# A change to a kernel

A Trainium2 kernel in raw Bass. Each change is traced through the code before it is run; then its result is given, and at the end why.

## The inputs

From the reference program:

~~~python
kernel_name = 'mk_adaln_attn_ffn_d2_seqx_r8_344e35'
~~~

The reference program's inputs, by name, type and shape:

~~~text
x: float32 [8, 128, 128]
cond_1024: float32 [8, 128]
L0_cond_router_W: float32 [256, 8]
L0_cond_router_bias: float32 [8]
L0_cond_w1: float32 [128, 256]
L0_cond_w3: float32 [128, 256]
L0_cond_w2: float32 [256, 128]
L0_cond_W1e: float32 [8, 128, 128]
L0_cond_W2e: float32 [8, 128, 128]
L0_attn_Win_f: float32 [512, 128]
L0_attn_convw_f: float32 [256, 4]
L0_attn_convb_f: float32 [256]
L0_attn_Wx_f: float32 [72, 256]
L0_attn_Wdt_f: float32 [256, 8]
L0_attn_bdt_f: float32 [256]
L0_attn_Alog_f: float32 [256, 32]
L0_attn_Dp_f: float32 [256]
L0_attn_Wout_f: float32 [128, 256]
L0_attn_ln_g_f: float32 [128]
L0_attn_ln_b_f: float32 [128]
L0_attn_Win_b: float32 [512, 128]
L0_attn_convw_b: float32 [256, 4]
L0_attn_convb_b: float32 [256]
L0_attn_Wx_b: float32 [72, 256]
L0_attn_Wdt_b: float32 [256, 8]
L0_attn_bdt_b: float32 [256]
L0_attn_Alog_b: float32 [256, 32]
L0_attn_Dp_b: float32 [256]
L0_attn_Wout_b: float32 [128, 256]
L0_attn_ln_g_b: float32 [128]
L0_attn_ln_b_b: float32 [128]
L0_attn_Wfuse: float32 [128, 256]
L0_attn_bfuse: float32 [128]
L0_cond2_Wx: float32 [128, 128]
L0_cond2_Wh: float32 [128, 128]
L0_cond2_b: float32 [128]
L0_ffn_weight: float32 [128, 128]
L1_cond_Wx: float32 [128, 512]
L1_cond_Wh: float32 [128, 512]
L1_cond_b: float32 [512]
L1_attn_Wr: float32 [128, 128]
L1_attn_Wk: float32 [128, 128]
L1_attn_Wv: float32 [128, 128]
L1_attn_Wo: float32 [128, 128]
L1_attn_decay: float32 [128]
L1_attn_ln_w: float32 [128]
L1_cond2_W1: float32 [128, 128]
L1_cond2_b1: float32 [128]
L1_cond2_W2: float32 [128, 128]
L1_cond2_b2: float32 [128]
L1_ffn_Wr: float32 [128, 8]
L1_ffn_router_bias: float32 [8]
L1_ffn_Wg: float32 [4, 128, 64]
L1_ffn_Wu: float32 [4, 128, 64]
L1_ffn_Wd: float32 [4, 64, 128]
L1_ffn_conv_w: float32 [4, 1, 128]
L1_ffn_conv_b: float32 [128]
~~~

## The kernel

This version passes the check below. Parts that the changes do not touch are left out, as marked.

~~~python
from contextlib import ExitStack
import concourse.bass as bass
from concourse import mybir
F32 = mybir.dt.float32
BF16 = mybir.dt.bfloat16
F16 = mybir.dt.float16
U32 = mybir.dt.uint32
ALU = mybir.AluOpType
ACT = mybir.ActivationFunctionType
AX_X = mybir.AxisListType.X
B, T, D = 8, 128, 128
N = B * T
HALF = N // 2
HB = B // 2
DI, NS, DC, DR = 256, 32, 4, 8
HS, E = 256, 8
G4 = 4
CH = 8
NCH = T // CH
CHB = CH * B
PT = 16
PW, PIECES = PT * B, T // PT
QUIET, TURNS = 2, 11
BD = 3 * NS + DR
SLOTS = 32
LIFT = 2.0 ** 14
LN2 = 0.6931471805599453
FAR = 1.0e24
def columns(parts):
    at, place = 0, {}
    for name, width in parts:
        place[name] = (at, at + width)
        at += width
    return place, at
MAMBA = [("WinuT", DI), ("WinzT", DI), ("taps", DC * DI), ("WxBD", 2 * BD), ("WxC", 2 * 3 * NS), ("WdtP", DI),
# ... lines 36 to 43 left out
CONF, WF = columns([("iota8", E), ("ident", 128), ("mean", 128), ("iotat", T), ("gate_lift", 1)])
CONB, WB = columns([("identb", 128), ("pick8", E * 128), ("less_mid", 3 * NS), ("less_lo", 3 * NS), ("pick46", 128), ("gate_rows", G4 * CHB),
                    ("pickpair", 256), ("pick32", NS * 128)])
def build(nc, pack0, pack1, conf, conb, out):
    ctx = ExitStack()
    with ctx:
        scopes = [ctx]
        def sb(name, shape, dt=F32):
            return scopes[-1].enter_context(nc.sbuf_tensor(name, shape, dt))
        def sem(name):
            return ctx.enter_context(nc.semaphore(name))
        p0 = sb("p0", [128, W0])
        p1 = sb("p1", [128, W1])
        cf = sb("cf", [128, WF])
        cb = sb("cb", [128, WB], BF16)
        PS = ctx.enter_context(nc.psum_tensor("PS", [128, 8, 512], F32))
        def w(name):
            for src, place in ((p0, PACK0), (p1, PACK1), (cf, CONF), (cb, CONB)):
                if name in place:
                    a, b = place[name]
                    return src[:, a:b]
            raise KeyError(name)
# ... lines 66 to 70 left out
        PADT = DC - 1 + T
        uin = [sb("uin_f", [128, B, PADT]), sb("uin_r", [128, B, PADT])]
        lnout = [sb("ln_fwd", [128, HALF]), sb("ln_bwd", [128, HALF])]
# ... lines 74 to 94 left out
        WfG = sb("WfG", [128, 2, D])
        bF = sb("bF", [128, 1])
        class Router:
# ... lines 98 to 119 left out
            def act(self, eng, bank):
                eng.wait_ge(self.logits, 1)
                eng.activation(self.s[:, :, :], PS[:, bank, 0:8 * E].rearrange("p (t e) -> p t e", e=E),
                               ACT.Sigmoid).then_inc(self.scored, 1)
            def dve(self, eng, bias, bank, multiply, consts):
                done = [0]
                def after(ins):
                    done[0] += 1
                    ins.then_inc(self.step, 1)
                    eng.wait_ge(self.step, done[0])
# ... lines 130 to 132 left out
                for t in range(8):
                    done[0] += 1
                    eng.max(self.top[:, t, :], self.sel[:, t, :]).then_inc(self.step, 1)
                eng.wait_ge(self.step, done[0])
                for t in range(8):
# ... lines 138 to 170 left out
            def pe_turn(self, eng, bank):
                n = 1 + 8 + 8 + 7 + (5 if self.guarded else 0) + 1 + 4
                eng.wait_ge(self.step, n)
                turned = PS[0:3 * E, bank, :].bitcast(BF16)
                for t in range(8):
                    mm = eng.transpose(turned[:, t * 128:(t + 1) * 128], self.parts[:, t, :], w("identb"))
                mm.then_inc(self.turned, 1)
        loads = ("tokens", "routing", "shared", "experts", "consts", "weights", "picks")
        loaded = {name: sem("loaded_" + name) for name in loads}
# ... lines 180 to 203 left out
        uc = sb("uc", [128, 2, 2, HALF])
        sz = sb("sz", [128, 2, 2, HALF])
        dt_ = sb("dt", [128, 2, 2, HALF])
        dtu = sb("dtu", [128, 2, 2, HALF])
# ... lines 208 to 211 left out
        spv = sb("spv", [128, 2, HALF])
        spe = sb("spe", [128, 2, HALF])
        spl = sb("spl", [128, 2, HALF])
        spq = sb("spq", [128, 2, HALF])
# ... lines 216 to 219 left out
        YB, CB, BB, AB, XB = (0, 1), (2, 3), 4, (5, 6), 7
# ... lines 221 to 224 left out
        k_yz, k_o, k_sq, k_cen, k_var, k_sd, k_rstd, k_n, k_fuse, k_x1 = (
            sem("back_" + n) for n in ("yz", "o", "sq", "cen", "var", "sd", "rstd", "n", "fuse", "x1"))
        def seqs(ap):
            return ap.rearrange("p (b t) -> p b t", t=T)
        def col(name, d, i):
            a = PACK1[name + "_" + "fb"[d]][0] + i
            return p1[:, a:a + 1]
        def pos(eng, s, v):
            if v > 0:
                eng.wait_ge(s, v)
        def turn_bank(cf, m):
            if cf != 0:
                return PS[:, XB, :]
            return PS[:, 1 if m in (4, 5, 6, 7, 10, 17, 18, 19, 20, 22) else 0, :]
        def side_pe(eng, m, cb, cf):
            X = turn_bank(cf, m)
            if cf is not None:
                th, d = divmod(cf, 2)
                tag = "fb"[d]
                if m < 2 * DC:
                    h, k = divmod(m, DC)
                    if m == 0 and cf == 0:
                        eng.wait_ge(m_in, 1)
                        eng.wait_ge(r0.scored, 1)
                        eng.wait_ge(prep_pool, POOL_FRONT)
                    elif m == 0:
                        eng.wait_ge(f_spv, 2 * cf)
                        pos(eng, k_rstd, 2 * (cf - 2))
                        pos(eng, k_x1, (cf - 2) // 2)
                        eng.wait_ge(m_rev if d else m_in, th + 1)
                        eng.wait_ge(m_in, 2)
                    elif k == 0 and cf == 0:
                        eng.wait_ge(prep_act, PREP_ACTS)
                    elif k == 0:
                        eng.wait_ge(f_v, 2 * cf + 1)
                    mm = eng.matmul(X, w("taps_" + tag)[:, k * DI + h * 128:k * DI + (h + 1) * 128],
                                    uin[d][:, th * HB:(th + 1) * HB, k:k + T], start=(k == 0), stop=(k == DC - 1))
                    if k == DC - 1:
                        mm.then_inc(f_u, 1)
                elif m in (8, 10):
                    h = (m - 8) // 2
                    if cf == 0:
                        eng.wait_ge(f_v, h + 1)
                    elif h:
                        eng.wait_ge(f_z, 2 * cf + 1)
                    else:
                        eng.wait_ge(f_v, 2 * cf + 2)
                    eng.matmul(X, w("WinzT_" + tag)[:, h * 128:(h + 1) * 128],
                               uin[d][:, th * HB:(th + 1) * HB, DC - 1:], start=True, stop=True).then_inc(f_zp, 1)
                elif m in (13, 14, 17, 18):
                    which, h = (0, m - 13) if m < 15 else (1, m - 17)
                    name, width = (("WxBD_", BD), ("WxC_", 3 * NS))[which]
                    if m == 13:
                        eng.wait_ge(f_uc, 2 * cf + 2)
                        eng.wait_ge(f_z, 2 * cf + (2 if cf else 1))
                    elif m == 17:
                        if cf:
                            eng.wait_ge(f_part, 6 * cf + 3)
                        else:
                            eng.wait_ge(f_z, 2)
                    mm = eng.matmul(X[0:width, :], w(name + tag)[:, h * width:(h + 1) * width], uc[:, cf % 2, h, :],
                                    start=(h == 0), stop=(h == 1), skip_group_check=True)
                    if h:
                        mm.then_inc(f_bc, 1)
                elif m in (15, 16, 19, 20):
                    which, i = (0, m - 15) if m < 17 else (1, m - 19)
                    eng.wait_ge(f_part, 6 * cf + copies(cf, which, i))
                    if m == 15:
                        eng.wait_ge(f_dtr, cf + 1)
                    eng.matmul(X[0:96, :], w(("less_mid", "less_lo")[i])[0:96, :], bc3[:, cf % 2, which, :],
                               start=False, stop=True, skip_group_check=True).then_inc(f_sub, 1)
                elif m in (21, 22):
                    h = m - 21
                    if h == 0 or cf == 0:
                        eng.wait_ge(f_part, 6 * cf + 6)
                    else:
                        eng.wait_ge(f_spv, 2 * cf + 1)
                    eng.matmul(X, w("WdtP_" + tag)[0:BD, h * 128:(h + 1) * 128], dtr[:, :], start=True,
                               stop=True).then_inc(f_dtp, 1)
            if cb is not None:
                if m in (25, 26):
                    h = m - 25
                    if h == 0:
                        eng.wait_ge(k_yz, 2 * cb + 2)
                        eng.wait_ge(prep_pool, POOL_BACK)
                        if cf is not None:
                            eng.wait_ge(f_spv, 2 * cf + 2)
                        else:
                            eng.wait_ge(f_spv, 8)
                            eng.wait_ge(k_rstd, 2 * cb)
                            eng.wait_ge(k_x1, cb // 2)
                    mm = eng.matmul(X, WoC[:, cb % 2, h, :], yz[:, h, :], start=(h == 0), stop=(h == 1))
                    if h:
                        mm.then_inc(k_o, 1)
                elif m == 27:
                    eng.wait_ge(k_sq, cb + 1)
                    eng.wait_ge(k_cen, cb + 1)
                    eng.matmul(X, meanw, sq[:, :], start=True, stop=True).then_inc(k_var, 1)
                elif m == 31 and cb % 2 == 1:
                    eng.wait_ge(k_n, cb + 1)
                    for i in range(2):
                        mm = eng.matmul(X, WfG[:, i, :], lnout[i][:, :], start=(i == 0), stop=(i == 1))
                    mm.then_inc(k_fuse, 1)
        def copies(cf, which, i):
            return 2 * i + which + 1 if cf == 0 else 3 * which + i + 1
        def side_act(eng, m, cb, cf):
            X = turn_bank(cf, m)
            if cf is not None:
                d, par = cf % 2, cf % 2
                if m in (3, 7):
                    h = (m - 3) // 4
                    eng.wait_ge(f_u, 2 * cf + h + 1)
                    pos(eng, f_z, 2 * cf - 1 + h)
                    eng.activation(th_[:, h, :], X, ACT.Tanh, scale=0.5, bias=cbh[:, d, h:h + 1]).then_inc(f_th, 1)
                    eng.activation(vu[:, h, :], X, ACT.Identity, bias=col("convb", d, h)).then_inc(f_v, 1)
                elif m in (8, 10):
                    h = (m - 8) // 2
                    eng.wait_ge(f_zp, 2 * cf + h + 1)
                    eng.wait_ge(f_uc, 2 * cf + h + 1)
                    eng.activation(th_[:, h, :], X, ACT.Tanh, scale=0.5).then_inc(f_tz, 1)
                elif m in (14, 18):
                    which = (m - 14) // 4
                    eng.wait_ge(f_bc, 2 * cf + which + 1)
                    if which == 0:
                        pos(eng, f_dtp, 2 * cf)
                        eng.activation(dtr[:, :], X[0:BD, :], ACT.Copy).then_inc(f_dtr, 1)
                    eng.activation(bc3[:, par, which, :], X[0:96, :], ACT.Copy).then_inc(f_part, 1)
                elif m in (15, 16, 19, 20):
                    which, i = (0, m - 15) if m < 17 else (1, m - 19)
                    subs = 2 * i + which + 1 if cf == 0 else 2 * which + i + 1
                    eng.wait_ge(f_sub, 4 * cf + subs)
                    eng.activation(bc3[:, par, which, :], X[0:96, :], ACT.Copy).then_inc(f_part, 1)
                elif m in (21, 22):
                    h = m - 21
                    eng.wait_ge(f_dtp, 2 * cf + h + 1)
                    pos(eng, f_dt, 2 * cf)
                    eng.activation(spv[:, h, :], X, ACT.Identity, bias=col("bdt", d, h)).then_inc(f_spv, 1)
                elif m == 23:
                    eng.wait_ge(f_spv, 2 * cf + 2)
                    for h in range(2):
                        eng.activation(spl[:, h, :], spv[:, h, :], ACT.Abs).then_inc(f_abs, 1)
                elif m == 24:
                    eng.wait_ge(f_abs, 2 * cf + 2)
                    for h in range(2):
                        eng.activation(spe[:, h, :], spl[:, h, :], ACT.Exp, scale=-1.0).then_inc(f_e, 1)
            if m == 25:
                eng.preload_act_table_set("natural_log_exp_and_others")
            if cf is not None and m in (25, 26):
                h = m - 25
                eng.wait_ge(f_e, 2 * cf + 2)
                eng.activation(spl[:, h, :], spe[:, h, :], ACT.Ln, bias=eps[:, 2:3]).then_inc(f_ln, 1)
            if cb is not None:
                if m == 26:
                    eng.wait_ge(k_o, cb + 1)
                    pos(eng, k_n, cb)
                    eng.activation(sq[:, :], X, ACT.Square).then_inc(k_sq, 1)
                    eng.activation(cen[:, :], X, ACT.Copy).then_inc(k_cen, 1)
                elif m == 27:
                    eng.wait_ge(k_var, cb + 1)
                    eng.activation(sd[:, :], X, ACT.Ln, bias=eps[:, 0:1]).then_inc(k_rstd, 1)
                elif m == 28:
                    eng.wait_ge(k_rstd, 2 * cb + 1)
                    eng.activation(sd[:, :], sd[:, :], ACT.Exp, scale=-0.5).then_inc(k_rstd, 1)
        def side_dve(eng, m, cb, cf):
            if cf is not None:
                par = cf % 2
                h = m % 2
                if m in (4, 8):
                    h = (m - 4) // 4
                    eng.wait_ge(f_th, 2 * cf + h + 1)
                    eng.wait_ge(f_v, 2 * cf + h + 1)
                    eng.scalar_tensor_tensor(uc[:, par, h, :], th_[:, h, :], 1.0, vu[:, h, :], ALU.add, ALU.mult)\
                       .then_inc(f_uc, 1)
                elif m in (9, 11):
                    h = (m - 9) // 2
                    eng.wait_ge(f_tz, 2 * cf + h + 1)
                    eng.scalar_tensor_tensor(sz[:, par, h, :], th_[:, h, :], 1.0, turn_bank(cf, m - 1), ALU.add,
                                             ALU.mult).then_inc(f_z, 1)
                elif m in (24, 25):
                    eng.wait_ge(f_e, 2 * cf + h + 1)
                    eng.tensor_scalar(spq[:, h, :], spe[:, h, :], 1.0, None, ALU.add).then_inc(f_q, 1)
                    eng.wait_ge(f_q, 6 * cf + 2 * h + 1)
                    eng.scalar_tensor_tensor(spq[:, h, :], spq[:, h, :], 1.0, spe[:, h, :], ALU.subtract,
                                             ALU.subtract).then_inc(f_q, 1)
                elif m == 26:
                    softplus_end(eng, cf, 0)
                elif m == 27:
                    dt_u(eng, cf, 0)
                    softplus_end(eng, cf, 1)
                elif m == 28:
                    dt_u(eng, cf, 1)
                elif m == 29:
                    eng.wait_ge(f_dtu, 2 * cf + 2)
                    eng.memset(dt_[:, par, :, :].rearrange("p h (b t) -> p h b t", t=T)[:, :, :, 0:1], FAR)\
                       .then_inc(f_far, 1)
            if cb is not None:
                d, th = cb % 2, cb // 2
                if m == 30:
                    eng.wait_ge(k_rstd, 2 * cb + 2)
                    dst = seqs(lnout[d][:, :])
                    eng.tensor_tensor(dst[:, :, ::-1] if d else dst, seqs(cen[:, :]), seqs(sd[:, :]), ALU.mult)\
                       .then_inc(k_n, 1)
                elif m == 31 and d == 1:
                    eng.wait_ge(k_fuse, th + 1)
                    dst = x1[:, :].rearrange("p (t b) -> p b t", b=B)[:, th * HB:(th + 1) * HB, :]
                    eng.scalar_tensor_tensor(dst, seqs(PS[:, XB, :]), bF[:, 0:1],
                                             seqs(xT[:, th * HALF:(th + 1) * HALF]), ALU.add, ALU.add)\
                       .then_inc(k_x1, 1)
        def softplus_end(eng, cf, h):
            eng.wait_ge(f_ln, 2 * cf + h + 1)
            eng.scalar_tensor_tensor(spl[:, h, :], spv[:, h, :], 0.0, spl[:, h, :], ALU.max, ALU.add)\
               .then_inc(f_q, 1)
            eng.wait_ge(f_q, 6 * cf + 5 + h)
            eng.tensor_tensor(dt_[:, cf % 2, h, :], spl[:, h, :], spq[:, h, :], ALU.subtract).then_inc(f_dt, 1)
        def dt_u(eng, cf, h):
            eng.wait_ge(f_dt, 2 * cf + h + 1)
            eng.scalar_tensor_tensor(dtu[:, cf % 2, h, :], uc[:, cf % 2, h, :], 0.5, dt_[:, cf % 2, h, :], ALU.mult,
                                     ALU.mult).then_inc(f_dtu, 1)
        units = [(th, "shared", m) for th in range(2) for m in range(2)]
        units += [(th, "expert", e) for th in range(2) for e in range(E)]
        PREP = 9
        POOL_FRONT = 2 * 7 + 2
        POOL_BACK = POOL_FRONT + 2 * 3
        PREP_ACTS = 11
# ... lines 449 to 454 left out
        first = {th: min(j for j, u in enumerate(units) if u[0] == th) for th in range(2)}
        last = {th: max(j for j, u in enumerate(units) if u[0] == th) for th in range(2)}
        SIDE_FROM = last[0] + 2
        PER_UNIT = 5
        ORDER = [*range(15), 17, 18, 15, 19, 16, 20, *range(21, SLOTS)]
        def moe_side(side, eng, j):
            lo = (j - SIDE_FROM) * PER_UNIT
            hi = lo + PER_UNIT if j < len(units) - 1 else SLOTS
            if j >= SIDE_FROM:
                for m in ORDER[lo:hi]:
                    side(eng, m, None, 0)
        def load_inputs(eng):
            def load(dst, src, place, a, b, name):
                lo, hi = place[a][0], place[b][1]
                eng.dma_start(dst[:, lo:hi], src[:, lo:hi]).then_inc(loaded[name], 16)
            load(p0, pack0, PACK0, "xT", "rbias", "tokens")
            load(cb, conb, CONB, "identb", "less_lo", "routing")
            load(p0, pack0, PACK0, "w1", "w2", "shared")
            load(cf, conf, CONF, "iota8", "gate_lift", "consts")
            load(p0, pack0, PACK0, "W1e", "W2e", "experts")
            load(p1, pack1, PACK1, "WinuT_f", "fcb", "weights")
            load(cb, conb, CONB, "pick46", "pick32", "picks")
            for name in loads:
                eng.wait_ge(loaded[name], 16)
        def moe_pool(eng):
# ... lines 480 to 483 left out
            for d in range(2):
                eng.memset(uin[d][:, :, 0:DC - 1], 0.0).then_inc(pads, 1)
            eng.memset(keep[:, :], 1.0).then_inc(pads, 1)
            eng.wait_ge(pads, 7)
            eng.memset(keep[:, :].rearrange("p (b t) -> p b t", t=PT)[:, :, 0:1], 0.0).then_inc(pads, 1)
            n = 0
            def did(ins):
                nonlocal n
                n += 1
                ins.then_inc(prep_pool, 1)
            def after(ins):
                did(ins)
                eng.wait_ge(prep_pool, n)
# ... lines 497 to 516 left out
            for th in range(2):
                if th:
                    L = 3 * D
# ... lines 520 to 539 left out
                eng.tensor_copy(uin[1][:, th * HB:(th + 1) * HB, DC - 1:],
                                uin[0][:, th * HB:(th + 1) * HB, :DC - 2:-1]).then_inc(m_rev, 1)
        def moe_pe(eng):
            eng.wait_ge(pads, 1)
# ... lines 544 to 546 left out
            for t in range(8):
                mm = eng.matmul(PS[:, 0, t * E:(t + 1) * E], xT[:, t * 128:(t + 1) * 128], w("RWx"),
                                start=False, stop=True, skip_group_check=True)
            mm.then_inc(r0.logits, 1)
            def accumulate(j):
                th, kind, i = units[j]
                wt = w("w2" if kind == "shared" else "W2e")[:, i * 128:(i + 1) * 128]
                eng.wait_ge(m_mul, j + 1)
                eng.matmul(PS[:, 6 + th, :], wt, mS[:, j % 2, :], start=(j == first[th]),
                           stop=(j == last[th]), skip_group_check=True).then_inc(m_acc, 1)
            def prepare(j):
                if j == PREP:
# ... lines 559 to 562 left out
                    for i in range(2):
                        mm = eng.matmul(PS[:, 1, 16:17], w("WfT")[:, i * 128:(i + 1) * 128], col("ln_b", i, 0),
                                        start=(i == 0), stop=(i == 1), skip_group_check=True)
                    mm.then_inc(prep_pe, 1)
                elif j == PREP + 2:
                    eng.wait_ge(prep_dve, 2)
# ... lines 569 to 601 left out
        def moe_act(eng):
            def prepare(j):
                if j == PREP:
# ... lines 605 to 609 left out
                    for d, tag in enumerate("fb"):
                        eng.activation(Aneg[:, d, :], w("Alog_" + tag), ACT.Exp).then_inc(prep_act, 1)
                    eng.wait_ge(prep_dve, 1)
                    eng.activation(ldec[:, :], sgd[:, :], ACT.Ln).then_inc(prep_act, 1)
# ... lines 614 to 632 left out
            for j, (th, kind, i) in enumerate(units):
# ... lines 634 to 636 left out
                eng.activation(mG[:, j % 2, :], PS[:, 2 + j % 2, :],
                               ACT.Silu if kind == "shared" else ACT.Gelu).then_inc(m_act, 1)
                prepare(j)
                moe_side(side_act, eng, j)
        def moe_dve(eng):
            def multiply(j):
                eng.wait_ge(m_act, j + 1)
                eng.wait_ge(m_b, j + 1)
                if j >= 2:
                    eng.wait_ge(m_acc, j - 1)
                eng.tensor_tensor(mS[:, j % 2, :], mG[:, j % 2, :], PS[:, 4 + j % 2, :], ALU.mult)\
                   .then_inc(m_mul, 1)
            n = 0
            def did(ins):
                nonlocal n
                n += 1
                ins.then_inc(prep_dve, 1)
            def after(ins):
                did(ins)
                eng.wait_ge(prep_dve, n)
# ... lines 657 to 670 left out
            def prepare_gate():
                eng.wait_ge(prep_act, 8)
                eng.scalar_tensor_tensor(c2h[:, :], c2t[:, :], 1.0, c2v[:, :], ALU.add, ALU.mult)\
                   .then_inc(prep_c2h, 1)
            def prepare_rest():
                eng.wait_ge(prep_act, 11)
                did(eng.tensor_scalar(g1[:, :], gate[:, :], 0.5, 1.5, ALU.mult, ALU.add))
                after(eng.tensor_scalar(qscale[:, :], qscale[:, :], 1e-5, None, ALU.max))
                did(eng.tensor_scalar(qthr[:, 0:1], qscale[:, :], 0.5, None, ALU.mult))
                after(eng.tensor_scalar(qthr[:, 1:2], qscale[:, :], -0.5, None, ALU.mult))
                did(eng.tensor_scalar(wq[:, :], w("WqT"), qthr[:, 0:1], qscale[:, 0:1], ALU.is_gt, ALU.mult))
                after(eng.tensor_scalar(qneg[:, :], w("WqT"), qthr[:, 1:2], qscale[:, 0:1], ALU.is_lt, ALU.mult))
                did(eng.tensor_tensor(wq[:, :], wq[:, :], qneg[:, :], ALU.subtract))
            def done(th):
                eng.wait_ge(m_acc, last[th] + 1)
                eng.tensor_scalar(uin[0][:, th * HB:(th + 1) * HB, DC - 1:], seqs(PS[:, 6 + th, :]), 1.0 / 3.0,
                                  None, ALU.mult).then_inc(m_in, 1)
# ... lines 688 to 710 left out
        PASSES, ALL = 4, 4 * NS
        def schedule(eng, step):
            for c in range(PASSES):
                for n in range(NS):
                    if c < PASSES - 1 or not QUIET <= n < QUIET + 2 * TURNS:
                        step(c, n, n % 2)
                    elif n == QUIET:
                        with eng.Fori(0, TURNS) as i:
                            step(c, i * 2 + QUIET, QUIET % 2)
                            step(c, i * 2 + (QUIET + 1), (QUIET + 1) % 2)
        def at_least(eng, s, base, rel):
            if not isinstance(rel, int):
                eng.wait_ge(s, rel + base)
            else:
                pos(eng, s, base + rel)
        def locate(c, n):
            if not isinstance(n, int):
                return c, n
            g = c * NS + n
            return (g // NS, g % NS) if g < ALL else None
        def neighbours(c):
            return (c - 1 if c else None), (c + 1 if c + 1 < PASSES else None)
        with nc.Block() as block:
            @block.sync
            def _(eng):
                load_inputs(eng)
            @block.tensor
            def _(eng):
                moe_pe(eng)
                def spread_b(c, n):
                    if locate(c, n) is None:
                        return
                    cc, nn = locate(c, n)
                    if isinstance(nn, int) and nn == 0:
                        eng.wait_ge(f_part, 6 * cc + 3)
                    at_least(eng, s_bc, c * NS, n)
                    eng.matmul(PS[:, BB, :], pick32[0:96, bass.ds(nn * 128, 128)], bc3[:, cc % 2, 0, :],
                               start=True, stop=True).then_inc(s_b, 1)
                def spread_c(c, n, slot):
                    if locate(c, n) is None:
                        return
                    cc, nn = locate(c, n)
                    if isinstance(nn, int) and nn == 0:
                        eng.wait_ge(f_part, 6 * cc + 6)
                    at_least(eng, s_hc, c * 2 * NS, n * 2 - 2)
                    eng.matmul(PS[:, CB[slot], :], pick32[0:96, bass.ds(nn * 128, 128)], bc3[:, cc % 2, 1, :],
                               start=True, stop=True).then_inc(s_c, 1)
                def add_y(c, n, slot):
                    for h in range(2):
                        at_least(eng, s_hc, c * 2 * NS, n * 2 + 1 + h)
                        eng.matmul(PS[:, YB[h], :], ident, hC[:, 2 * slot + h, :], start=False,
                                   stop=(isinstance(n, int) and n % NS == NS - 1),
                                   skip_group_check=True).then_inc(s_y, 1)
# ... lines 764 to 785 left out
            def _(eng):
                moe_act(eng)
                def copy_b(c, n, slot):
                    if locate(c, n) is None:
                        return
                    at_least(eng, s_b, c * NS, n + 1)
                    at_least(eng, s_dbu, c * 2 * NS, n * 2 - 2)
                    eng.activation(Bsb[:, slot, :], PS[:, BB, :], ACT.Copy).then_inc(s_bc, 1)
                def decay(c, n, h):
                    if locate(c, n) is None:
                        return
                    cc, nn = locate(c, n)
                    if isinstance(nn, int) and nn == 0:
                        eng.wait_ge(f_far, cc + 1)
                    at_least(eng, s_h, c * 2 * NS, n * 2 - 1 + h)
                    eng.activation(PS[:, AB[h], :], dt_[:, cc % 2, h, :], ACT.Exp,
                                   scale=Aneg[:, cc % 2, bass.ds(nn + h * NS, 1)]).then_inc(s_da, 1)
                def step(c, n, slot):
                    decay(c, n + 1, 0)
                    copy_b(c, n + 2, slot)
                    decay(c, n + 1, 1)
                    if isinstance(n, int):
                        side_act(eng, n, *neighbours(c))
# ... lines 809 to 817 left out
            def _(eng):
                moe_pool(eng)
                def step(c, n, slot):
                    if isinstance(n, int) and n == 0:
                        eng.wait_ge(f_dtu, c + 1)
                    at_least(eng, s_bc, c * NS, n + 1)
                    for h in range(2):
                        at_least(eng, s_h, c * 2 * NS, n * 2 - 3 + h)
                        eng.tensor_tensor(dBu[:, 2 * slot + h, :], dtu[:, c % 2, h, :], Bsb[:, slot, :], ALU.mult)\
                           .then_inc(s_dbu, 1)
                schedule(eng, step)
# ... lines 829 to 831 left out
                def product(c, n, slot, h):
                    at_least(eng, s_h, c * 2 * NS, n * 2 + 1 + h)
                    at_least(eng, s_c, c * NS, n + 1)
                    at_least(eng, s_y, c * 2 * NS, n * 2 - 3 + h)
                    eng.tensor_tensor(hC[:, 2 * slot + h, :], hst[:, 2 * slot + h, :], PS[:, CB[slot], :],
                                      ALU.mult).then_inc(s_hc, 1)
                def scan(c, n, slot, h):
                    at_least(eng, s_da, c * 2 * NS, n * 2 + 1 + h)
                    at_least(eng, s_dbu, c * 2 * NS, n * 2 + 1 + h)
                    at_least(eng, s_hc, c * 2 * NS, n * 2 - 3 + h)
                    eng.tensor_tensor_scan(hst[:, 2 * slot + h, :], PS[:, AB[h], :], dBu[:, 2 * slot + h, :],
                                           0.0, ALU.mult, ALU.add).then_inc(s_h, 1)
                def gated(c):
                    eng.wait_ge(s_y, (c + 1) * 2 * NS)
                    for h in range(2):
                        eng.tensor_tensor(yz[:, h, :], sz[:, c % 2, h, :], PS[:, YB[h], :], ALU.mult)\
                           .then_inc(k_yz, 1)
                def step(c, n, slot):
                    static = isinstance(n, int)
                    scan(c, n, slot, 0)
                    if not (static and c == 0 and n == 0):
                        product(c, n - 1, 1 - slot, 1)
                    scan(c, n, slot, 1)
                    product(c, n, slot, 0)
                    if static and n == 0 and c:
                        gated(c - 1)
                    if static:
                        side_dve(eng, n, *neighbours(c))
# ... lines 860 to 877 left out
        RB, LB, FB = (0, 1), (2, 3), 4
        BR = 64 + G4
        LAG = 2
        TAIL, AFTER = 33, 33
        PAD = (DC - 1) * B
# ... lines 883 to 885 left out
        def pair(name, shape, dt=F32):
            return [sb(f"{name}{i}", shape, dt) for i in range(2)]
# ... lines 888 to 907 left out
        NEWTON, ROUTE = 11, 13
        def tail_at(part, eng, t):
            for p in range(PIECES):
                k = t - PT * (p + 1)
                if 0 <= k < TAIL:
                    part(eng, p, k)
        def bt(ap):
            return ap.rearrange("p (b t) -> p b t", t=PT)
        def tb(ap):
            return ap.rearrange("p (t b) -> p b t", b=B)
        def tail_pe(eng, p, k):
            i, S = p % 2, slice(p * PW, (p + 1) * PW)
            V = slice(PAD + p * PW, PAD + (p + 1) * PW)
# ... lines 921 to 946 left out
            elif 18 <= k < 22:
# ... lines 948 to 951 left out
                if q == 3:
                    mm.then_inc(t_gu, 1)
            elif k == 25:
                eng.wait_ge(t_rt, ROUTE * (p + 1))
                eng.transpose(PS[0:3 * E, 4, 192:256].bitcast(BF16), parts2[i][:, :], w("identb")).then_inc(t_tr, 1)
            elif k == 26:
                eng.wait_ge(t_gT, p + 1)
                pos(eng, t_pass, p)
                for q, sel in enumerate((w("pickpair")[0:3 * E, 0:128], w("pickpair")[0:3 * E, 128:256],
                                         w("pick46")[0:3 * E, :], w("pick8")[0:3 * E, 7 * 128:8 * 128])):
                    mm = eng.matmul(AB6[:, q * PW:(q + 1) * PW], sel, gT2[i][:, :], start=True, stop=True,
                                    skip_group_check=True)
                mm.then_inc(t_pick, 1)
            elif k == 31:
                eng.wait_ge(t_m3, p + 1)
                for q in range(2):
                    mm = eng.matmul(AB7[:, 0:PW], w("Wd")[:, q * 128:(q + 1) * 128], m3_[i][:, q * PW:(q + 1) * PW],
                                    start=(q == 0), stop=(q == 1), skip_group_check=True)
                mm.then_inc(t_acc, 1)
        def tail_act(eng, p, k):
            i = p % 2
            if k == 0:
                eng.wait_ge(t_kv, 3 * p + 1)
                eng.activation(rr[i][:, :], AB5[:, 0:PW], ACT.Tanh, scale=0.5 / LIFT).then_inc(t_r, 1)
            elif k == 1:
                eng.wait_ge(t_kv, 3 * p + 2)
                eng.activation(kk[i][:, :], AB5[:, PW:2 * PW], ACT.Copy, scale=1.0 / (LIFT * LIFT)).then_inc(t_k, 1)
            elif k == 8:
                eng.wait_ge(t_yy, p + 1)
# ... lines 981 to 988 left out
            elif k == 17:
                eng.wait_ge(t_lg, p + 1)
                eng.activation(tl[i][:, :], AB4[:, 136:136 + E], ACT.Tanh, scale=0.5).then_inc(t_tl, 1)
            elif k == 22:
                eng.wait_ge(t_gu, p + 1)
# ... lines 994 to 997 left out
        def tail_dve(eng, p, k):
            i = p % 2
            V = slice(PAD + p * PW, PAD + (p + 1) * PW)
            def newton(n, ins):
                ins.then_inc(t_n, 1)
                eng.wait_ge(t_n, NEWTON * p + n)
            def route(n, ins):
                ins.then_inc(t_rt, 1)
                eng.wait_ge(t_rt, ROUTE * p + n)
# ... lines 1007 to 1084 left out
        def tail_pool(eng, p, k):
            i, S = p % 2, slice(p * PW, (p + 1) * PW)
            V = slice(PAD + p * PW, PAD + (p + 1) * PW)
# ... lines 1088 to 1107 left out
                def did(ins):
                    nonlocal n
                    n += 1
                    ins.then_inc(t_cv, 1)
                    eng.wait_ge(t_cv, n)
                def tap(dst, q, second):
                    src, by = vp[:, p * PW + q * B:(p + 1) * PW + q * B], p1[:, a0 + q:a0 + q + 1]
                    if second is None:
                        return eng.tensor_scalar(dst[i][:, :], src, by, None, ALU.mult)
                    return eng.tensor_scalar(dst[i][:, :], src, by, second, ALU.mult, ALU.add)
# ... lines 1118 to 1133 left out
                def preload_rnn(c):
                    if c >= 2:
                        eng.wait_ge(r_h, (c - 1) * CH)
                    eng.matmul(PS[:, RB[c % 2], 0:CHB], w("WxR"), x1[:, c * CHB:(c + 1) * CHB], start=True,
                               stop=False, skip_group_check=True)
                def rnn_step(t):
                    c, s = divmod(t, CH)
                    if t:
                        eng.wait_ge(r_h, t)
                    eng.matmul(PS[:, RB[c % 2], s * B:(s + 1) * B], w("WhR"),
                               hr[:, (t - 1) * B:t * B] if t else condT, start=False, stop=True,
                               skip_group_check=True).then_inc(r_mm, 1)
                def ternary(c):
                    eng.wait_ge(r_h, (c + 1) * CH)
                    if c:
                        eng.wait_ge(r_x2, c)
                    eng.matmul(PS[:, FB, 0:CHB], wq[:, :], hr[:, c * CHB:(c + 1) * CHB], start=True, stop=True)\
                       .then_inc(r_ffn, 1)
                def gates(c):
                    return PS[:, LB[c % 2], 0:G4 * CHB]
                def preload_bias(c):
                    eng.wait_ge(r_x2, c + 1)
                    if c >= 2:
                        eng.wait_ge(l_g, (c - 1) * CH)
                    eng.matmul(gates(c), bL3[0:BR, :], w("gate_rows")[0:BR, :], start=True, stop=False,
                               skip_group_check=True)
                def preload_gate(c, g):
                    eng.matmul(gates(c).rearrange("p (s g b) -> p s g b", g=G4, b=B)[:, :, g, :],
                               WxLs[:, g * 128:(g + 1) * 128],
                               x2[:, c * CHB:(c + 1) * CHB].rearrange("p (s b) -> p s b", b=B), start=False,
                               stop=False, skip_group_check=True)
                def lstm_step(t):
                    c, s = divmod(t, CH)
                    def into(g):
                        return gates(c)[:, (s * G4 + g) * B:(s * G4 + g + 1) * B]
# ... lines 1169 to 1261 left out
            def _(eng):
                for t in range(T + AFTER):
                    tail_at(tail_pool, eng, t)
            @block.sync
            def _(eng):
                for p in range(PIECES):
                    eng.wait_ge(t_res, p + 1)
                    eng.dma_start(out[:, p * PW:(p + 1) * PW], res[:, p * PW:(p + 1) * PW]).then_inc(stored, 16)
                eng.wait_ge(stored, 16 * PIECES)
def kernel(**inputs):
# ... lines 1272 to 1276 left out
    def packed(place, width, parts):
        a = np.zeros((128, width), np.float32)
        for name, v in parts.items():
            lo, hi = place[name]
            v = np.asarray(v)
            v = v.reshape(v.shape[0], -1)
            a[:v.shape[0], lo:lo + v.shape[1]] = v
        return a
    def blocks(m, rows=128):
        return m.reshape(-1, rows, m.shape[1]).transpose(1, 0, 2)
    def spaced(m):
        a = np.zeros((96, m.shape[1]), np.float32)
        for i in range(0, 96, 32):
            a[i:i + G4] = m
        return a
    def row128(v):
        return np.broadcast_to(v[None, :], (128, v.shape[0]))
# ... lines 1294 to 1345 left out
    args = [nc.dram_tensor(k, v.shape, mybir.dt.from_np(v.dtype), kind="ExternalInput").ap() for k, v in arrays.items()]
    out = nc.dram_tensor("y", (128, N), F32, kind="ExternalOutput").ap()
# ... lines 1348 to 1352 left out
~~~

## The check

Each version is built for the chip and then run in the instruction-level simulator with its race detector on. The run must end, and the outputs must be finite and agree with the reference within bounds. A version can fail by a data race, a semaphore race, a deadlock, NaN or inf, wrong values, a read of memory that it has not written, or a refusal by the build. The simulator fills memory that was never written with NaN and refuses most reads of bytes that still belong to an earlier tile.

## Change 1, to the kernel above

~~~diff
--- before.py
+++ after.py
@@ -20,7 +20,7 @@
 CHB = CH * B
 PT = 16
 PW, PIECES = PT * B, T // PT
-QUIET, TURNS = 2, 11
+QUIET, TURNS = 2, 10
 BD = 3 * NS + DR
 SLOTS = 32
 LIFT = 2.0 ** 14
@@ -235,7 +235,7 @@
         def turn_bank(cf, m):
             if cf != 0:
                 return PS[:, XB, :]
-            return PS[:, 1 if m in (4, 5, 6, 7, 10, 17, 18, 19, 20, 22) else 0, :]
+            return PS[:, 1 if 4 <= m < 8 or m in (13, 15) or m >= 19 else 0, :]
         def side_pe(eng, m, cb, cf):
             X = turn_bank(cf, m)
             if cf is not None:
@@ -248,7 +248,7 @@
                         eng.wait_ge(r0.scored, 1)
                         eng.wait_ge(prep_pool, POOL_FRONT)
                     elif m == 0:
-                        eng.wait_ge(f_spv, 2 * cf)
+                        eng.wait_ge(f_part, 6 * cf)
                         pos(eng, k_rstd, 2 * (cf - 2))
                         pos(eng, k_x1, (cf - 2) // 2)
                         eng.wait_ge(m_rev if d else m_in, th + 1)
@@ -261,165 +261,172 @@
                                     uin[d][:, th * HB:(th + 1) * HB, k:k + T], start=(k == 0), stop=(k == DC - 1))
                     if k == DC - 1:
                         mm.then_inc(f_u, 1)
-                elif m in (8, 10):
-                    h = (m - 8) // 2
+                elif m in (15, 17):
+                    h = (m - 15) // 2
                     if cf == 0:
-                        eng.wait_ge(f_v, h + 1)
+                        eng.wait_ge(f_spv, h + 1)
                     elif h:
                         eng.wait_ge(f_z, 2 * cf + 1)
                     else:
-                        eng.wait_ge(f_v, 2 * cf + 2)
+                        eng.wait_ge(f_spv, 2 * cf + 2)
                     eng.matmul(X, w("WinzT_" + tag)[:, h * 128:(h + 1) * 128],
                                uin[d][:, th * HB:(th + 1) * HB, DC - 1:], start=True, stop=True).then_inc(f_zp, 1)
-                elif m in (13, 14, 17, 18):
-                    which, h = (0, m - 13) if m < 15 else (1, m - 17)
+                elif m in (9, 10, 19, 20):
+                    which, h = (0, m - 9) if m < 11 else (1, m - 19)
                     name, width = (("WxBD_", BD), ("WxC_", 3 * NS))[which]
-                    if m == 13:
+                    if m == 9:
                         eng.wait_ge(f_uc, 2 * cf + 2)
+                    elif m == 19:
                         eng.wait_ge(f_z, 2 * cf + (2 if cf else 1))
-                    elif m == 17:
-                        if cf:
-                            eng.wait_ge(f_part, 6 * cf + 3)
-                        else:
-                            eng.wait_ge(f_z, 2)
                     mm = eng.matmul(X[0:width, :], w(name + tag)[:, h * width:(h + 1) * width], uc[:, cf % 2, h, :],
                                     start=(h == 0), stop=(h == 1), skip_group_check=True)
                     if h:
                         mm.then_inc(f_bc, 1)
-                elif m in (15, 16, 19, 20):
-                    which, i = (0, m - 15) if m < 17 else (1, m - 19)
-                    eng.wait_ge(f_part, 6 * cf + copies(cf, which, i))
-                    if m == 15:
+                elif m in (11, 12, 21, 22):
+                    which, i = (0, m - 11) if m < 13 else (1, m - 21)
+                    eng.wait_ge(f_part, 6 * cf + 3 * which + i + 1)
+                    if m == 11:
                         eng.wait_ge(f_dtr, cf + 1)
                     eng.matmul(X[0:96, :], w(("less_mid", "less_lo")[i])[0:96, :], bc3[:, cf % 2, which, :],
                                start=False, stop=True, skip_group_check=True).then_inc(f_sub, 1)
-                elif m in (21, 22):
-                    h = m - 21
+                elif m in (13, 14):
+                    h = m - 13
+                    if h == 0:
+                        eng.wait_ge(f_dtr, cf + 1)
                     if h == 0 or cf == 0:
-                        eng.wait_ge(f_part, 6 * cf + 6)
+                        eng.wait_ge(f_part, 6 * cf + 3)
                     else:
                         eng.wait_ge(f_spv, 2 * cf + 1)
                     eng.matmul(X, w("WdtP_" + tag)[0:BD, h * 128:(h + 1) * 128], dtr[:, :], start=True,
                                stop=True).then_inc(f_dtp, 1)
             if cb is not None:
-                if m in (25, 26):
-                    h = m - 25
+                if m in (23, 24):
+                    h = m - 23
                     if h == 0:
                         eng.wait_ge(k_yz, 2 * cb + 2)
                         eng.wait_ge(prep_pool, POOL_BACK)
                         if cf is not None:
-                            eng.wait_ge(f_spv, 2 * cf + 2)
+                            eng.wait_ge(f_part, 6 * cf + 6)
                         else:
-                            eng.wait_ge(f_spv, 8)
+                            eng.wait_ge(f_part, 24)
                             eng.wait_ge(k_rstd, 2 * cb)
                             eng.wait_ge(k_x1, cb // 2)
                     mm = eng.matmul(X, WoC[:, cb % 2, h, :], yz[:, h, :], start=(h == 0), stop=(h == 1))
                     if h:
                         mm.then_inc(k_o, 1)
-                elif m == 27:
+                elif m == 25:
                     eng.wait_ge(k_sq, cb + 1)
                     eng.wait_ge(k_cen, cb + 1)
                     eng.matmul(X, meanw, sq[:, :], start=True, stop=True).then_inc(k_var, 1)
-                elif m == 31 and cb % 2 == 1:
-                    eng.wait_ge(k_n, cb + 1)
-                    for i in range(2):
-                        mm = eng.matmul(X, WfG[:, i, :], lnout[i][:, :], start=(i == 0), stop=(i == 1))
-                    mm.then_inc(k_fuse, 1)
-        def copies(cf, which, i):
-            return 2 * i + which + 1 if cf == 0 else 3 * which + i + 1
+                elif m in (29, 30) and cb % 2 == 1:
+                    i = m - 29
+                    if i == 0:
+                        eng.wait_ge(k_rstd, 2 * cb + 1)
+                    eng.wait_ge(k_n, cb + i)
+                    mm = eng.matmul(X, WfG[:, i, :], lnout[i][:, :], start=(i == 0), stop=(i == 1))
+                    if i:
+                        mm.then_inc(k_fuse, 1)
         def side_act(eng, m, cb, cf):
             X = turn_bank(cf, m)
             if cf is not None:
                 d, par = cf % 2, cf % 2
-                if m in (3, 7):
+                if m == 1 and cf:
+                    eng.preload_act_table_set("exp_and_others")
+                elif m in (3, 7):
                     h = (m - 3) // 4
                     eng.wait_ge(f_u, 2 * cf + h + 1)
                     pos(eng, f_z, 2 * cf - 1 + h)
                     eng.activation(th_[:, h, :], X, ACT.Tanh, scale=0.5, bias=cbh[:, d, h:h + 1]).then_inc(f_th, 1)
                     eng.activation(vu[:, h, :], X, ACT.Identity, bias=col("convb", d, h)).then_inc(f_v, 1)
-                elif m in (8, 10):
-                    h = (m - 8) // 2
+                elif m in (15, 17):
+                    h = (m - 15) // 2
                     eng.wait_ge(f_zp, 2 * cf + h + 1)
                     eng.wait_ge(f_uc, 2 * cf + h + 1)
                     eng.activation(th_[:, h, :], X, ACT.Tanh, scale=0.5).then_inc(f_tz, 1)
-                elif m in (14, 18):
-                    which = (m - 14) // 4
+                elif m in (10, 20):
+                    which = (m - 10) // 10
                     eng.wait_ge(f_bc, 2 * cf + which + 1)
                     if which == 0:
                         pos(eng, f_dtp, 2 * cf)
                         eng.activation(dtr[:, :], X[0:BD, :], ACT.Copy).then_inc(f_dtr, 1)
                     eng.activation(bc3[:, par, which, :], X[0:96, :], ACT.Copy).then_inc(f_part, 1)
-                elif m in (15, 16, 19, 20):
-                    which, i = (0, m - 15) if m < 17 else (1, m - 19)
-                    subs = 2 * i + which + 1 if cf == 0 else 2 * which + i + 1
-                    eng.wait_ge(f_sub, 4 * cf + subs)
+                elif m in (11, 12, 21, 22):
+                    which, i = (0, m - 11) if m < 13 else (1, m - 21)
+                    eng.wait_ge(f_sub, 4 * cf + 2 * which + i + 1)
                     eng.activation(bc3[:, par, which, :], X[0:96, :], ACT.Copy).then_inc(f_part, 1)
-                elif m in (21, 22):
-                    h = m - 21
+                elif m in (13, 14):
+                    h = m - 13
                     eng.wait_ge(f_dtp, 2 * cf + h + 1)
                     pos(eng, f_dt, 2 * cf)
                     eng.activation(spv[:, h, :], X, ACT.Identity, bias=col("bdt", d, h)).then_inc(f_spv, 1)
-                elif m == 23:
+                elif m == 16:
                     eng.wait_ge(f_spv, 2 * cf + 2)
                     for h in range(2):
                         eng.activation(spl[:, h, :], spv[:, h, :], ACT.Abs).then_inc(f_abs, 1)
-                elif m == 24:
-                    eng.wait_ge(f_abs, 2 * cf + 2)
-                    for h in range(2):
-                        eng.activation(spe[:, h, :], spl[:, h, :], ACT.Exp, scale=-1.0).then_inc(f_e, 1)
-            if m == 25:
+                if m in (17, 18):
+                    h = m - 17
+                    eng.wait_ge(f_abs, 2 * cf + h + 1)
+                    eng.activation(spe[:, h, :], spl[:, h, :], ACT.Exp, scale=-1.0).then_inc(f_e, 1)
+            if m == (24 if cf is None else 18):
                 eng.preload_act_table_set("natural_log_exp_and_others")
-            if cf is not None and m in (25, 26):
-                h = m - 25
+            if cf is not None and m in (20, 21):
+                h = m - 20
                 eng.wait_ge(f_e, 2 * cf + 2)
                 eng.activation(spl[:, h, :], spe[:, h, :], ACT.Ln, bias=eps[:, 2:3]).then_inc(f_ln, 1)
             if cb is not None:
-                if m == 26:
+                if m == 24:
                     eng.wait_ge(k_o, cb + 1)
                     pos(eng, k_n, cb)
                     eng.activation(sq[:, :], X, ACT.Square).then_inc(k_sq, 1)
                     eng.activation(cen[:, :], X, ACT.Copy).then_inc(k_cen, 1)
-                elif m == 27:
+                elif m == 25:
                     eng.wait_ge(k_var, cb + 1)
                     eng.activation(sd[:, :], X, ACT.Ln, bias=eps[:, 0:1]).then_inc(k_rstd, 1)
-                elif m == 28:
+                elif m == 26:
                     eng.wait_ge(k_rstd, 2 * cb + 1)
                     eng.activation(sd[:, :], sd[:, :], ACT.Exp, scale=-0.5).then_inc(k_rstd, 1)
         def side_dve(eng, m, cb, cf):
             if cf is not None:
                 par = cf % 2
-                h = m % 2
                 if m in (4, 8):
                     h = (m - 4) // 4
                     eng.wait_ge(f_th, 2 * cf + h + 1)
                     eng.wait_ge(f_v, 2 * cf + h + 1)
                     eng.scalar_tensor_tensor(uc[:, par, h, :], th_[:, h, :], 1.0, vu[:, h, :], ALU.add, ALU.mult)\
                        .then_inc(f_uc, 1)
-                elif m in (9, 11):
-                    h = (m - 9) // 2
+                elif m in (16, 18):
+                    h = (m - 16) // 2
                     eng.wait_ge(f_tz, 2 * cf + h + 1)
                     eng.scalar_tensor_tensor(sz[:, par, h, :], th_[:, h, :], 1.0, turn_bank(cf, m - 1), ALU.add,
                                              ALU.mult).then_inc(f_z, 1)
-                elif m in (24, 25):
+                elif m in (19, 20):
+                    h = m - 19
                     eng.wait_ge(f_e, 2 * cf + h + 1)
                     eng.tensor_scalar(spq[:, h, :], spe[:, h, :], 1.0, None, ALU.add).then_inc(f_q, 1)
                     eng.wait_ge(f_q, 6 * cf + 2 * h + 1)
                     eng.scalar_tensor_tensor(spq[:, h, :], spq[:, h, :], 1.0, spe[:, h, :], ALU.subtract,
                                              ALU.subtract).then_inc(f_q, 1)
-                elif m == 26:
-                    softplus_end(eng, cf, 0)
+                elif 21 <= m < 27:
+                    h, i = divmod(m - 21, 3)
+                    if i == 0:
+                        eng.wait_ge(f_ln, 2 * cf + h + 1)
+                        eng.scalar_tensor_tensor(spl[:, h, :], spv[:, h, :], 0.0, spl[:, h, :], ALU.max, ALU.add)\
+                           .then_inc(f_q, 1)
+                    elif i == 1:
+                        eng.wait_ge(f_q, 6 * cf + 5 + h)
+                        eng.tensor_tensor(dt_[:, par, h, :], spl[:, h, :], spq[:, h, :], ALU.subtract)\
+                           .then_inc(f_dt, 1)
+                    else:
+                        eng.wait_ge(f_dt, 2 * cf + h + 1)
+                        eng.scalar_tensor_tensor(dtu[:, par, h, :], uc[:, par, h, :], 0.5, dt_[:, par, h, :],
+                                                 ALU.mult, ALU.mult).then_inc(f_dtu, 1)
                 elif m == 27:
-                    dt_u(eng, cf, 0)
-                    softplus_end(eng, cf, 1)
-                elif m == 28:
-                    dt_u(eng, cf, 1)
-                elif m == 29:
                     eng.wait_ge(f_dtu, 2 * cf + 2)
                     eng.memset(dt_[:, par, :, :].rearrange("p h (b t) -> p h b t", t=T)[:, :, :, 0:1], FAR)\
                        .then_inc(f_far, 1)
             if cb is not None:
                 d, th = cb % 2, cb // 2
-                if m == 30:
+                if m == 28:
                     eng.wait_ge(k_rstd, 2 * cb + 2)
                     dst = seqs(lnout[d][:, :])
                     eng.tensor_tensor(dst[:, :, ::-1] if d else dst, seqs(cen[:, :]), seqs(sd[:, :]), ALU.mult)\
@@ -430,16 +437,6 @@
                     eng.scalar_tensor_tensor(dst, seqs(PS[:, XB, :]), bF[:, 0:1],
                                              seqs(xT[:, th * HALF:(th + 1) * HALF]), ALU.add, ALU.add)\
                        .then_inc(k_x1, 1)
-        def softplus_end(eng, cf, h):
-            eng.wait_ge(f_ln, 2 * cf + h + 1)
-            eng.scalar_tensor_tensor(spl[:, h, :], spv[:, h, :], 0.0, spl[:, h, :], ALU.max, ALU.add)\
-               .then_inc(f_q, 1)
-            eng.wait_ge(f_q, 6 * cf + 5 + h)
-            eng.tensor_tensor(dt_[:, cf % 2, h, :], spl[:, h, :], spq[:, h, :], ALU.subtract).then_inc(f_dt, 1)
-        def dt_u(eng, cf, h):
-            eng.wait_ge(f_dt, 2 * cf + h + 1)
-            eng.scalar_tensor_tensor(dtu[:, cf % 2, h, :], uc[:, cf % 2, h, :], 0.5, dt_[:, cf % 2, h, :], ALU.mult,
-                                     ALU.mult).then_inc(f_dtu, 1)
         units = [(th, "shared", m) for th in range(2) for m in range(2)]
         units += [(th, "expert", e) for th in range(2) for e in range(E)]
         PREP = 9
@@ -455,13 +452,11 @@
         first = {th: min(j for j, u in enumerate(units) if u[0] == th) for th in range(2)}
         last = {th: max(j for j, u in enumerate(units) if u[0] == th) for th in range(2)}
         SIDE_FROM = last[0] + 2
-        PER_UNIT = 5
-        ORDER = [*range(15), 17, 18, 15, 19, 16, 20, *range(21, SLOTS)]
+        PER_UNIT, EARLY = 3, 17
         def moe_side(side, eng, j):
-            lo = (j - SIDE_FROM) * PER_UNIT
-            hi = lo + PER_UNIT if j < len(units) - 1 else SLOTS
             if j >= SIDE_FROM:
-                for m in ORDER[lo:hi]:
+                lo = min((j - SIDE_FROM) * PER_UNIT, EARLY)
+                for m in range(lo, min(lo + PER_UNIT, EARLY) if j < len(units) - 1 else SLOTS):
                     side(eng, m, None, 0)
         def load_inputs(eng):
             def load(dst, src, place, a, b, name):
~~~

### Trace

1. The diff in order.
- `TURNS` 11 to 10: the quiet loop of the last pass.
- `turn_bank`: banks 0 and 1 for `cf == 0`.
- `side_pe`: dt projection moves to m=13,14, z to 15,17, B to 9..12, C to 19..22, output projection to 23,24, mean to 25, fuse to 29,30; waits on `f_part`, `f_spv`, `f_z`, `k_rstd`, `k_n` change.
- `side_act`: the same renumbering; Abs 16, Exp 17,18, Ln 20,21, norm 24..26, plus a preload at m=1.
- `side_dve`: z 16,18, softplus 19..26, FAR 27, norm 28; the helpers are inlined.
- `moe_side`: `PER_UNIT, EARLY = 3, 17`, and `ORDER` is gone.

2. Does the quiet loop swallow a needed slot? In pass 3, n=2..21 run inside `Fori` without side work. There `cf` is None and cb=2, with slots PE 23,24,25, ACT 24,25,26, DVE 28. All are at least 22, so they are static. The old bound of 23 would have lost m=23. The last turn i=9 gives n=20,21, and static n=22 follows. Closed.

3. Does `moe_side` visit each m once? The printed list gives `last[0]`=11, so SIDE_FROM=13: lo=0,3,6,9,12, then 15 covering 15..16, then j=19 covering 17..31. Should left-out lines re-sort the units so that SIDE_FROM is 11, j=17,18 get empty ranges and j=19 still gets 17..31. Closed either way.

4. Banks for cf=0. Bank 0: m=0..3, 9..12, 14, 17. Bank 1: m=4..7, 13, 15, 19..22. ACT readers use the same m, and DVE uses `turn_bank(cf, m - 1)`: 15 gives bank 1, 17 gives bank 0. Reuse:
- m=9 follows `f_uc` 2, behind both `f_v`.
- m=13 in bank 1 follows the m=7 readers through the same wait.
- m=14 in bank 0 waits `f_part` 3, after the B copies.
- m=15 waits `f_spv` 1 (bank 1), m=17 `f_spv` 2 (bank 0).
- m=19 waits `f_z` 1, the DVE read of bank 1.
No `start=True` falls in the same bank inside 9..12 or 19..22, so the subtractions find their has_written bits, which the Trainium skill's PSUM page says a start matmul clears for the whole bank.

5. Bank 7 for cf=1, by numbers. m=0 waits `f_part` 6 and `m_in` 2, which frees the expert accumulator. m=4 waits `f_v` 3; m=9 `f_uc` 4. m=10 brings `f_bc` to 3; ACT copies `dtr`, then `bc3`, `f_part` 7. m=11 waits 6+0+0+1=7, `f_sub` 5; ACT waits 4+0+0+1=5. m=12 waits 8, and ACT brings 9. m=13 waits 9; m=14 `f_spv` 3; m=15 `f_spv` 4; m=17 `f_z` 3; m=19 `f_z` 4; m=21 waits 6+3+0+1=10, ACT `f_sub` 4+2+0+1=7; m=22 waits 11, and ACT reaches 12. Each write follows the last read of the bank. cf=3 starts at `f_part` 18, `k_rstd` 2, with cb=0 finished in pass 1: 2*(3-2)=2. Agrees.

6. The back part. m=23 waits `f_part` 6cf+6, the last C copy; without cf it waits 24=6*4, `k_rstd` 2cb and `k_x1` cb//2. m=25 waits `k_sq` and `k_cen`. m=29 with cb=1 waits `k_rstd` 3, so the Ln read of the variance is done, and `k_n` 1, so `lnout[0]` exists; m=30 waits `k_n` 2 for `lnout[1]`. DVE m=31 waits `k_fuse` 1. The next bank 7 write, cb=2 m=23, waits `k_x1` 1. Closed.

7. Could SBUF reuse break with the new order? `th_[h]` for z waits `f_uc` 2cf+h+1. The next `th_` write waits `f_z` 2cf-1+h. `dtr` waits `f_dtp` 2cf, both earlier readers. `spv` waits `f_dt` 2cf, after the max reads and the subtraction; that wait also covers `spl`, `spq` and `spe`. Abs to Exp has `f_abs` 2cf+h+1, and Ln over `spl` waits `f_e` 2cf+2. `sq`, `cen` and `sd` are rewritten after `k_n` cb. `bc3` of parity par is rewritten behind `f_bc`, which the PE raises after the spreads of pass cf-2; the skill's TensorE page states matmuls complete in program order.

8. `f_q` counts: m=19 gives 6cf+1,2; m=20 3,4; m=21 5; m=24 6. Waits: 6cf+1, 6cf+3, 6cf+5 at m=22, 6cf+6 at m=25. `dtu` waits `f_dt` 2cf+1 and 2cf+2 at m=23,26; FAR waits `f_dtu` 2cf+2. Every counter here is raised by compute instructions of one engine, so no wait is ambiguous.

9. Deadlock? PE waits on work of slot m-1: 9 on DVE 8, 11 on ACT 10, 19 on DVE 18, 23 on ACT 22, 25 on ACT 24. m=30 waits on DVE 28. ACT waits on PE of the same slot, as 10, 15, 20 show; DVE 16, 18 on ACT 15, 17, and 19, 21 on ACT 17, 20. No slot waits on a later one. In the expert units, m=9's DVE 8 and m=19's DVE 16 lie in earlier units. `decay` at n=31 wants `f_far`, raised at m=27.

10. Tables: for `cf` above 0, m=1 loads `exp_and_others`, with Exp and Tanh, before the Tanh at 3; Ln's set is loaded at 18 after the Exp, or at 24 in the last pass before the Ln at 25. Legal.

11. Banks 0 and 1 become `YB` in pass 0. The last cf=0 readers are now ACT m=22 (bank 1) and DVE m=18 (bank 0), no longer the two `spv` copies. `add_y` waits `s_hc`, which comes from DVE after its m=18 (strict FIFO) and needs `s_c`, whose `spread_c` waited `f_part` 6. Closed for `add_y`. It has `start=False`, so an opening matmul probably stands in the omitted PE lines; what it waits on is unseen, and for `cf == 0` `side_pe` waits no further than `f_z` 1 and `f_part` 5. The call for cb=3 after the passes is unseen too.

12. Every printed count closes. The riskiest new access is the reuse of banks 0 and 1 by Y after the reordered cf=0 work; the printed close is `at_least(eng, s_hc, ...)` with `eng.wait_ge(f_part, 6 * cc + 6)`. The forecast is a pass, with a bank race at the unseen opening of Y as the remaining risk.

Verdict before the run: it passes the check (chance of passing: 70 in 100).

### Result

The version passed the check.

## Why change 1 passed

A near version failed with a data race:

~~~text
PsumBankConflict: PSUM bank conflict (core 0): Activation READ(PS) and the earlier PE WRITE(PS) both use PSUM bank 7, partitions 0-31, and nothing orders them: the earlier instruction is PE instruction #697 and engine Activation is only synchronized with PE instructions through #696.
Prior Instruction I-1353 :  PE Matmult wait:S[back_n]>=3 out=[dt.float32@PS_set+3584:[[4096, 128], [1, 512]]] in=[dt.float32@ln_fwd_set:[[512, 128], [1, 512]], dt.float32@WfG_set:[[256, 128], [1, 128]]] start_tensor_calc=True stop_tensor_calc=False tile_size=(128, 128) tile_position=(0, 0) 
[cut]
~~~

From that version to this one (the hunks that bear on the fault; 13 others are left out):

~~~diff
--- before.py
+++ after.py
@@ -315,10 +315,12 @@
                     if h:
                         mm.then_inc(k_o, 1)
-                elif m == 26:
+                elif m == 25:
                     eng.wait_ge(k_sq, cb + 1)
                     eng.wait_ge(k_cen, cb + 1)
                     eng.matmul(X, meanw, sq[:, :], start=True, stop=True).then_inc(k_var, 1)
-                elif m in (30, 31) and cb % 2 == 1:
-                    i = m - 30
+                elif m in (29, 30) and cb % 2 == 1:
+                    i = m - 29
+                    if i == 0:
+                        eng.wait_ge(k_rstd, 2 * cb + 1)
                     eng.wait_ge(k_n, cb + i)
                     mm = eng.matmul(X, WfG[:, i, :], lnout[i][:, :], start=(i == 0), stop=(i == 1))
@@ -349,37 +351,37 @@
                         eng.activation(dtr[:, :], X[0:BD, :], ACT.Copy).then_inc(f_dtr, 1)
                     eng.activation(bc3[:, par, which, :], X[0:96, :], ACT.Copy).then_inc(f_part, 1)
-                elif m in (12, 13, 22, 23):
-                    which, i = (0, m - 12) if m < 14 else (1, m - 22)
+                elif m in (11, 12, 21, 22):
+                    which, i = (0, m - 11) if m < 13 else (1, m - 21)
                     eng.wait_ge(f_sub, 4 * cf + 2 * which + i + 1)
                     eng.activation(bc3[:, par, which, :], X[0:96, :], ACT.Copy).then_inc(f_part, 1)
-                elif m in (14, 15):
-                    h = m - 14
+                elif m in (13, 14):
+                    h = m - 13
                     eng.wait_ge(f_dtp, 2 * cf + h + 1)
                     pos(eng, f_dt, 2 * cf)
                     eng.activation(spv[:, h, :], X, ACT.Identity, bias=col("bdt", d, h)).then_inc(f_spv, 1)
-                elif m == 17:
+                elif m == 16:
                     eng.wait_ge(f_spv, 2 * cf + 2)
                     for h in range(2):
                         eng.activation(spl[:, h, :], spv[:, h, :], ACT.Abs).then_inc(f_abs, 1)
-                if m in (18, 19):
-                    h = m - 18
+                if m in (17, 18):
+                    h = m - 17
                     eng.wait_ge(f_abs, 2 * cf + h + 1)
                     eng.activation(spe[:, h, :], spl[:, h, :], ACT.Exp, scale=-1.0).then_inc(f_e, 1)
-            if m == (25 if cf is None else 20):
+            if m == (24 if cf is None else 18):
                 eng.preload_act_table_set("natural_log_exp_and_others")
-            if cf is not None and m in (22, 24):
-                h = (m - 22) // 2
+            if cf is not None and m in (20, 21):
+                h = m - 20
                 eng.wait_ge(f_e, 2 * cf + 2)
                 eng.activation(spl[:, h, :], spe[:, h, :], ACT.Ln, bias=eps[:, 2:3]).then_inc(f_ln, 1)
             if cb is not None:
-                if m == 25:
+                if m == 24:
                     eng.wait_ge(k_o, cb + 1)
                     pos(eng, k_n, cb)
                     eng.activation(sq[:, :], X, ACT.Square).then_inc(k_sq, 1)
                     eng.activation(cen[:, :], X, ACT.Copy).then_inc(k_cen, 1)
-                elif m == 26:
+                elif m == 25:
                     eng.wait_ge(k_var, cb + 1)
                     eng.activation(sd[:, :], X, ACT.Ln, bias=eps[:, 0:1]).then_inc(k_rstd, 1)
-                elif m == 27:
+                elif m == 26:
                     eng.wait_ge(k_rstd, 2 * cb + 1)
                     eng.activation(sd[:, :], sd[:, :], ACT.Exp, scale=-0.5).then_inc(k_rstd, 1)
~~~

The fragile place is the fuse pair into bank 7. The change splits it over slots 29 and 30, so its first matmul's operand wait is met as soon as `lnout[0]` exists: `eng.wait_ge(k_n, cb + i)` with i=0 asks only for cb. That count was reached by the previous back part and says nothing about the current one.

In the near version it was the only wait. The message shows PE #697 with `wait:S[back_n]>=3`, reading `ln_fwd_set` and writing bank 7, so cb=3 and i=0. Activation is synchronized through #696, likely the mean matmul that raises `k_var`. The Activation read is not named; likely it is `eng.activation(sd[:, :], X, ACT.Ln, ...)`, which reads the variance that #697 overwrites.

This version adds `if i == 0: eng.wait_ge(k_rstd, 2 * cb + 1)`, which is 7 for cb=3. That Ln itself raises `k_rstd` to 7, so the read has ended. In the starting kernel both matmuls sat at m=31 behind `k_n` cb+1, which follows `k_rstd` 2cb+2.

The rule, that two engines touching one bank and quadrant must be ordered, comes from the message and from the Trainium skill's PSUM page. The simulator pass shows nothing about the chip.

The trace in hindsight. The forecast was right. Step 6 decided it: "waits `k_rstd` 3, so the Ln read of the variance is done" is the line whose absence broke the near version, worked there for cb=1; for cb=3 the value is 7. Step 11 rested on left-out lines, the opening of Y in banks 0 and 1; the pass settles that doubt and the unseen cb=3 call for the simulator only. Step 12 called Y's banks the riskiest reuse, while the near version's run showed bank 7 at the fuse to be the delicate place.

To carry over. When a matmul pair is split so that its first half starts on an older operand's count, check that some wait still covers the last read of the PSUM bank it overwrites, since the operand count may already have been met one part earlier.
